# A change to a kernel

A Trainium2 kernel in raw Bass. Each change is traced through the code before it is run; then its result is given, and at the end why.

## The inputs

From the reference program:

~~~python
kernel_name = 'mk_sandwich_d2_jaxref_r8_e1bb50'
~~~

The reference program's inputs, by name, type and shape:

~~~text
L0_attn_data: float32 [2, 1024, 128]
L0_attn_W_qkv: float32 [128, 3072]
L0_attn_b_qkv: float32 [3072]
L0_attn_W_out: float32 [1024, 128]
L0_attn_b_out: float32 [128]
L0_ffn_enc_W: float32 [128, 256]
L0_ffn_enc_b: float32 [256]
L0_ffn_s2c_W: float32 [256, 64]
L0_ffn_s2c_b: float32 [64]
L0_ffn_rW1: float32 [64, 64]
L0_ffn_rb1: float32 [64]
L0_ffn_rW2: float32 [64, 8]
L0_ffn_rb2: float32 [8]
L0_ffn_We1: float32 [8, 64, 128]
L0_ffn_be1: float32 [8, 128]
L0_ffn_We2: float32 [8, 128, 64]
L0_ffn_be2: float32 [8, 64]
L0_ffn_c2s_W: float32 [64, 256]
L0_ffn_c2s_b: float32 [256]
L0_ffn_dec_W: float32 [256, 128]
L0_ffn_dec_b: float32 [128]
L0_ffn_ln_g: float32 [128]
L0_ffn_ln_b: float32 [128]
L1_attn_w_qkv: float32 [384, 128]
L1_attn_b_qkv: float32 [384]
L1_attn_w_o: float32 [128, 128]
L1_attn_b_o: float32 [128]
L1_ffn_Wr: float32 [128, 8]
L1_ffn_W1: float32 [8, 128, 512]
L1_ffn_b1: float32 [8, 512]
L1_ffn_W2: float32 [8, 512, 128]
L1_ffn_b2: float32 [8, 128]
~~~

## The kernel

This version passes the check below. Parts that the changes do not touch are left out, as marked.

~~~python
from contextlib import ExitStack
import concourse.bass as bass
from concourse import mybir
F32 = mybir.dt.float32
F32R = mybir.dt.float32r
BF16 = mybir.dt.bfloat16
ALU = mybir.AluOpType
ACT = mybir.ActivationFunctionType
X = mybir.AxisListType.X
P = 128
EPS = 1e-5
BANK = 512
TILES = BANK // P
LEAST = -3.0e38
HEADS, HD = 16, 64
PAIRS = HEADS // 2
RING = 4
# ... lines 18 to 24 stand in the diff
    if not (isinstance(value, int) and value <= 0):
        eng.wait_ge(sem, value)
class Chain:
    def __init__(self, eng, sem, before=0):
        self.eng, self.sem, self.before, self.n = eng, sem, before, 0
    def link(self, ins):
        ins.then_inc(self.sem, 1)
        self.n += 1
        self.eng.wait_ge(self.sem, self.before + self.n)
def embed(nc, m, s):
    with ExitStack() as ctx:
# ... lines 36 to 39 left out
        turned = [ctx.enter_context(nc.psum_tensor(f"em_turned{c}", [P, BANK], F32)) for c in range(4)]
        block = ctx.enter_context(nc.Block())
        @block.sync
        def _(sp):
            sp.dma_start(m.b_out[:, :], m.inputs["b_out_row"].unsqueeze(1)).then_inc(s["bias_loaded"], 16)
            for c in range(4):
                n, t0 = c // 2, (c % 2) * TILES
                sp.dma_start(m.x[:, c * TILES:(c + 1) * TILES, :],
# ... lines 48 to 58 left out
        def _(dve):
# ... lines 60 to 62 left out
            for c in range(4):
# ... lines 64 to 71 left out
                ch.link(nc.vector.reciprocal(rstd[:, c, :], rstd[:, c, :]))
# ... lines 73 to 76 left out
            for c in range(4):
                dve.wait_ge(s["em_hi"], c + 1)
                cols = slice(c * BANK, (c + 1) * BANK)
                nc.vector.tensor_tensor(m.xT_lo[:, cols], m.xT[:, cols], m.xT_hi[:, cols].bitcast(F32),
                                        ALU.subtract).then_inc(s["em_lo"], 1)
        @block.scalar
        def _(act):
# ... lines 84 to 88 left out
            for c in range(4):
                act.wait_ge(s["em_turned"], c + 1)
                cols = slice(c * BANK, (c + 1) * BANK)
                nc.scalar.copy(m.xT[:, cols], turned[c][:, :])
                nc.scalar.copy(m.xT_hi[:, cols], turned[c][:, :]).then_inc(s["em_hi"], 1)
# ... lines 94 to 101 left out
def attention(nc, m, s):
    with ExitStack() as ctx:
        def sb(name, shape, dt=F32):
            return ctx.enter_context(nc.sbuf_tensor(name, shape, dt))
        w_raw = sb("w_raw", [P, 2, P])
        w_hi = sb("w_hi", [P, 2, P], F32R)
        w_lo = sb("w_lo", [P, 2, P], F32R)
        w_v = sb("w_v", [P, P])
        w_out = sb("w_out", [P, P])
        b_qk = sb("b_qk", [P, 2])
        b_v = sb("b_v", [P, P])
        q_both = [[sb(f"q_both{b}{h}", [P, 1024], F32R) for h in range(2)] for b in range(2)]
        q_shift = [[sb(f"q_shift{b}{h}", [P, 1024], F32R) for h in range(2)] for b in range(2)]
        k_hi = [[sb(f"k_hi{b}{h}", [P, 1024], F32R) for h in range(2)] for b in range(2)]
        k_lo = [[sb(f"k_lo{b}{h}", [P, 1024], F32R) for h in range(2)] for b in range(2)]
        v = [sb(f"v{b}", [P, 8, P]) for b in range(2)]
        probs = [sb(f"probs{h}", [P, RING, 1024]) for h in range(2)]
        key_sum = [[sb(f"key_sum{b}{h}", [P, 1024]) for h in range(2)] for b in range(2)]
# ... lines 120 to 126 stand in the diff
        shared = [ctx.enter_context(nc.psum_tensor(f"shared{b}", [P, BANK], F32)) for b in range(2)]
        HALF = [slice(0, HD), slice(HD, P)]
        OTHER = [HALF[1], HALF[0]]
        SHIFT_ROW = [HD, 0]
        C = [slice(0, BANK), slice(BANK, 2 * BANK)]
        def order_of_uses(prev, nxt):
# ... lines 133 to 148 stand in the diff
                self.before, self.at = before, order_of_uses(prev, nxt)
            def bank(self, *name):
                return self.at[name] % 2
            def earlier(self, *name):
                return self.before + self.at[name] // 2
        PREP, POST = PREP_USES // 2, POST_USES // 2
        prologue = Uses(0, prev=False)
        def uses_in(p, n, first=False, last=False):
            if first:
                return Uses(PREP, prev=False)
            return Uses(2 * PREP + (p * 2 + n - 1) * (PREP + POST), nxt=not last)
        epilogue = Uses(2 * PREP + (2 * PAIRS - 2) * (PREP + POST) + POST, nxt=False)
        W = m.inputs["W_qkv"].rearrange("d (c n) -> d c n", c=3)
        B = m.inputs["b_qkv"].rearrange("(c n) -> n c", c=3)
        block = ctx.enter_context(nc.Block())
        @block.sync
        def _(sp):
            def load_pair(p):
                cols = bass.ts(p, P)
                sp.dma_start(w_raw[:, :, :], W[:, 0:2, cols]).then_inc(s["pair_loaded"], 16)
                sp.dma_start(w_v[:, :], W[:, 2, cols]).then_inc(s["pair_loaded"], 16)
# ... lines 170 to 188 stand in the diff
                wait(pe, s["shared_free"][u.bank(*name)], u.earlier(*name))
# ... lines 190 to 222 stand in the diff
                for c in range(2):
                    out = take(u, f"row{h}", c)
                    for t in range(TILES):
                        j = c * TILES + t
# ... lines 227 to 244 stand in the diff
                    wait(pe, s["raw_out_ready"], p * 2 + n)
                for c in range(2):
# ... lines 247 to 253 stand in the diff
                for c in range(2):
                    out = take(u, "sum", c)
                    for h in range(2):
                        last = nc.tensor.matmul(out[HALF[h], :], m.ones[:, HALF[h]], key_sum[n][h][:, C[c]],
                                                start=True, stop=True)
                    last.then_inc(s["shared_full"][u.bank("sum", c)], 1)
            def project_out(u, p, n):
                pe.wait_ge(s["w_out_loaded"], p * 16 + 16)
                pe.wait_ge(s["normalised"], p * 2 + n + 1)
                for c in range(2):
                    out = take(u, "proj", c)
                    nc.tensor.matmul(out[:, :], w_out[:, :], heads_out[:, C[c]], start=True, stop=True
                                     ).then_inc(s["shared_full"][u.bank("proj", c)], 1)
            def step(p, n, prepared, first=False, last=False):
# ... lines 268 to 304 stand in the diff
            with pe.Fori(1, PAIRS - 1) as p:
                u = step(p, 0, uses_in(p - 1, 1))
# ... lines 307 to 313 stand in the diff
        def _(act):
            def got(u, *name):
                act.wait_ge(s["shared_full"][u.bank(*name)], u.earlier(*name) + 1)
                return shared[u.bank(*name)]
            def leading(u, what, n):
                j = "qk".index(what)
                if what == "q":
                    places = [(q_both[n][0], 0, 0), (q_shift[n][0], 0, 0), (q_both[n][1], 1, 1), (q_shift[n][1], 1, 1)]
                else:
                    places = [(k_hi[n][0], 0, 0), (k_hi[n][0], 1, 0), (k_hi[n][1], 0, 1), (k_hi[n][1], 1, 1)]
                for c in range(2):
                    ps = got(u, what, c)
                    for to, half, h in places:
                        last = nc.scalar.activation(to[HALF[half], C[c]], ps[HALF[h], :], ACT.Identity,
                                                    bias=b_qk[HALF[h], j:j + 1])
                    last.then_inc(s["leading_ready"], 1)
            def shift_rows(u, h, n):
                r = SHIFT_ROW[h]
                for c in range(2):
# ... lines 333 to 338 stand in the diff
                    act.wait_ge(s["scores_ready"][h], st * 8 + kt + 1)
                    if kt >= RING or not first:
                        act.wait_ge(s["weighed"], st * 8 + kt - RING + 1)
                        act.wait_ge(s["keys_added"][h], st * 7 + (max(kt - RING, 1) if kt >= RING else kt + RING - 7))
                    nc.scalar.activation(probs[h][:, kt % RING, :], scores[h][:, :], ACT.Exp,
                                         scale=HD ** -0.5).then_inc(s["exp_done"][h], 1)
            def fetch_out(p, n):
                st = p * 2 + n
                act.wait_ge(s["weighed"], st * 8 + 8)
                wait(act, s["normalised"], st)
                nc.scalar.copy(raw_out[:, :], pv[:, :]).then_inc(s["raw_out_ready"], 1)
            def step(p, n, first=False, last=False):
                u = uses_in(p, n, first, last)
                for kt in range(8):
# ... lines 353 to 365 stand in the diff
            act.wait_ge(s["filled"], 1)
            leading(prologue, "q", 0)
            leading(prologue, "k", 0)
            shift_rows(prologue, 0, 0)
            shift_rows(prologue, 1, 0)
            step(0, 0, first=True)
            step(0, 1)
            with act.Fori(1, PAIRS - 1) as p:
                step(p, 0)
                step(p, 1)
# ... lines 376 to 381 stand in the diff
                dve.wait_ge(s["shared_full"][u.bank(*name)], u.earlier(*name) + 1)
                return shared[u.bank(*name)]
            def done(u, *name):
                dve.wait_ge(s["shared_free"][u.bank(*name)], u.earlier(*name) + 1)
            def remainders(u, what, p, n):
                j = "qk".index(what)
                for c in range(2):
                    ps = got(u, what, c)
                    dve.wait_ge(s["leading_ready"], (p * 2 + n) * 4 + 2 * j + c + 1)
                    for h in range(2):
                        lead = (q_both if what == "q" else k_hi)[n][h][HALF[h], C[c]]
                        to = q_both[n][h][OTHER[h], C[c]] if what == "q" else k_lo[n][h][HALF[h], C[c]]
                        last = nc.vector.scalar_tensor_tensor(out=to, in0=ps[HALF[h], :], scalar=b_qk[HALF[h], j:j + 1],
                                                              in1=lead.bitcast(F32), op0=ALU.add, op1=ALU.subtract)
                    last.then_inc(s["shared_free"][u.bank(what, c)], 1)
            def values(u, n):
                bias = b_v[:, :].unsqueeze(1).broadcast_to([P, TILES, P])
                for j in range(2):
                    ps = got(u, "v", j)
                    nc.vector.tensor_tensor(v[n][:, j * TILES:(j + 1) * TILES, :],
                                            ps[:, :].rearrange("p (t d) -> p t d", t=TILES), bias, ALU.add
                                            ).then_inc(s["shared_free"][u.bank("v", j)], 1)
            def find_maxima(u, slot):
                for i in MAXIMA[slot]:
                    h, qt, kc = i // 16, i % 16 // 2, i % 2
                    ps = got(u, "max", i)
                    nc.vector.tensor_reduce(maxima[:, h, qt, kc:kc + 1], ps[:, :], X, ALU.max
                                            ).then_inc(s["shared_free"][u.bank("max", i)], 1)
                    if i % 16 == 15:
                        done(u, "max", i - 1)
# ... lines 412 to 424 stand in the diff
                for c in range(2):
                    ps = got(u, "proj", c)
                    y = m.yT[:, n * 1024 + c * BANK:n * 1024 + (c + 1) * BANK]
                    nc.vector.tensor_tensor(y, ps[:, :], y, ALU.add).then_inc(s["shared_free"][u.bank("proj", c)], 1)
            def split_weights(p):
                dve.wait_ge(s["pair_loaded"], p * 64 + 64)
                nc.vector.tensor_copy(w_hi[:, :, :], w_raw[:, :, :]).then_inc(s["w_hi_ready"], 1)
                dve.wait_ge(s["w_hi_ready"], p + 1)
                nc.vector.tensor_tensor(w_lo[:, :, :], w_raw[:, :, :], w_hi[:, :, :].bitcast(F32), ALU.subtract
                                        ).then_inc(s["w_split"], 1)
            def step(p, n, first=False, last=False):
# ... lines 436 to 444 stand in the diff
                    if kt == 0:
# ... lines 446 to 455 stand in the diff
            nc.vector.memset(m.yT[:, :], 0.0).then_inc(s["yT_clear"], 1)
            dve.wait_ge(s["yT_clear"], 1)
            nc.vector.tensor_scalar(m.yT[:, :], m.yT[:, :], m.b_out[:, 0:1], None, ALU.add)
            remainders(prologue, "q", 0, 0)
            remainders(prologue, "k", 0, 0)
            values(prologue, 0)
            for slot in MAXIMA:
                find_maxima(prologue, slot)
            step(0, 0, first=True)
            step(0, 1)
            with dve.Fori(1, PAIRS - 1) as p:
                step(p, 0)
# ... lines 468 to 474 stand in the diff
            for b in range(2):
                nc.gpsimd.memset(q_shift[b][0][OTHER[0], :].bitcast(F32), 0.0)
                nc.gpsimd.memset(q_shift[b][1][OTHER[1], :].bitcast(F32), 0.0)
                nc.gpsimd.memset(k_lo[b][0][OTHER[0], :].bitcast(F32), 0.0)
                last = nc.gpsimd.memset(k_lo[b][1][OTHER[1], :].bitcast(F32), 0.0)
            last.then_inc(s["cleared"], 1)
            pool.wait_ge(s["cleared"], 1)
            for b in range(2):
                for h in range(2):
                    r = SHIFT_ROW[h]
                    last = nc.gpsimd.memset(k_lo[b][h][r:r + 1, :].bitcast(F32), 1.0)
            last.then_inc(s["filled"], 1)
            def step(p, n, first=False):
                st = p * 2 + n
                for kt in range(1, 8):
                    for h in range(2):
                        pool.wait_ge(s["exp_done"][h], st * 8 + kt + 1)
                        if kt == 1:
                            if not (first or (isinstance(p, int) and p == 0)):
                                pool.wait_ge(s["normalised"], st - 1)
                            a = probs[h][:, 0, :]
                        else:
                            pool.wait_ge(s["keys_added"][h], st * 7 + kt - 1)
# ... lines 498 to 500 left out
            step(0, 0, first=True)
            step(0, 1)
            with pool.Fori(1, PAIRS) as p:
                step(p, 0)
                step(p, 1)
class Norms:
    def __init__(self, nc, chain, carrier, var_ready, root_ready, eps, stats, mv, rstd, i, each):
        self.nc, self.chain, self.var_ready, self.root_ready, self.eps = nc, chain, var_ready, root_ready, eps
        self.carrier = carrier
        self.stats, self.mv, self.rstd, self.done = stats, mv, rstd, i * each
    def norm(self, src, out):
# ... lines 512 to 520 left out
        self.done = self.done + 1
        dve.wait_ge(self.root_ready, self.done)
        self.chain.link(nc.vector.reciprocal(self.rstd[:, :], self.rstd[:, :]))
# ... lines 524 to 527 left out
    def root(self, act):
        self.done = self.done + 1
        act.wait_ge(self.var_ready, self.done)
# ... lines 531 to 534 left out
def pick_two(nc, ch, t, logits, bias, rank, weights_wanted, weights_ready, value):
# ... lines 536 to 544 left out
    def choose(values, best, chosen):
        ch.link(nc.vector.tensor_reduce(best[:, :], values, X, ALU.max))
        ch.link(nc.vector.tensor_tensor(t.score[:, :, :], values, wide(best), ALU.is_equal))
        ch.link(nc.vector.tensor_tensor(t.score[:, :, :], t.score[:, :, :], ranks, ALU.mult))
        ch.link(nc.vector.tensor_reduce(t.first[:, :], t.score[:, :, :], X, ALU.max))
        ch.link(nc.vector.tensor_tensor(chosen[:, :, :], t.score[:, :, :], wide(t.first), ALU.is_equal))
# ... lines 551 to 563 left out
def gating_buffers(sb, name):
    g = Buffers()
    g.logit, g.score, g.rest, g.chosen1, g.chosen2, g.gates = (
        sb(f"{name}_{what}", [P, TILES, EXPERTS]) for what in ("logit", "score", "rest", "chosen1", "chosen2", "gates"))
    g.best1, g.best2, g.first, g.gap, g.weight1, g.weight2 = (
        sb(f"{name}_{what}", [P, TILES]) for what in ("best1", "best2", "first", "gap", "weight1", "weight2"))
# ... lines 570 to 573 left out
def ffn0(nc, m, s):
    with ExitStack() as ctx:
        def sb(name, shape, dt=F32):
            return ctx.enter_context(nc.sbuf_tensor(name, shape, dt))
# ... lines 578 to 594 left out
        yT = sb("yT_chunk", [P, BANK])
        post = sb("post", [P, TILES, P])
        xn = sb("xn", [P, TILES, P])
        xT_hi, xT_lo = sb("xT_hi_chunk", [P, BANK], F32R), sb("xT_lo_chunk", [P, BANK], F32R)
        spikes = sb("spikes", [P, 2, BANK])
        cont = sb("cont", [P, BANK], F32R)
        router = sb("router", [M0, BANK])
        hidden = [sb(f"hidden{b}", [P, BANK]) for b in range(2)]
        part = sb("part", [P, TILES, M0])
        mixed = sb("mixed", [P, TILES, M0])
        gates_T = sb("gates_T", [EXPERTS, BANK])
        moe = sb("moe", [M0, BANK])
        decoded = sb("decoded", [P, TILES, P])
        xT2 = sb("xT2", [P, BANK])
        stats, mv, rstd = sb("stats0", [P, TILES, 6]), sb("mv0", [P, TILES, 2]), sb("rstd0", [P, TILES])
        g = gating_buffers(sb, "g0")
        def pb(name, shape):
            return ctx.enter_context(nc.psum_tensor(name, shape, F32))
        turned = pb("turned", [P, BANK])
        wide = pb("wide", [P, 2, BANK])
        narrow = pb("narrow", [P, BANK])
        small = pb("small", [P, BANK])
        hid = [pb(f"hid{b}", [P, BANK]) for b in range(2)]
        eout = pb("eout", [P, BANK])
# ... lines 619 to 624 left out
        def _(sp):
            def load(dst, src):
                sp.dma_start(dst, src).then_inc(s["f0_loaded"], 16)
# ... lines 628 to 656 left out
        def _(pe):
# ... lines 658 to 660 left out
            last.then_inc(s["qkv_turned"], 1)
            pe.wait_ge(s["f0_zeros"], 1)
            pe.wait_ge(s["f0_split"], 1)
            pe.wait_ge(s["qkv_T_ready"], 1)
            with pe.Fori(0, CHUNKS) as i:
# ... lines 666 to 691 left out
                for c in range(2):
                    cols = slice(c * P, (c + 1) * P)
# ... lines 694 to 751 left out
        def _(act):
            act.wait_ge(s["qkv_turned"], 1)
            nc.scalar.copy(qkv_T[:, :, :], turned[:, 0:3 * P].rearrange("p (c d) -> p c d", c=3)
                           ).then_inc(s["qkv_T_ready"], 1)
            with act.Fori(0, CHUNKS) as i:
                now = i + 1
                norms = Norms(nc, None, m.carrier, s["f0_var"], s["f0_root"], m.eps, stats, mv, rstd, i, NORMS0)
                nc.scalar.copy(yT[:, :], m.yT[:, bass.ts(i, BANK)]).then_inc(s["f0_yT"], 1)
# ... lines 760 to 762 left out
                nc.scalar.copy(xT_hi[:, :], turned[:, :]).then_inc(s["f0_xT_hi"], 1)
# ... lines 764 to 784 left out
                nc.scalar.copy(gates_T[:, :], small[0:EXPERTS, :]).then_inc(s["f0_gates_T"], 1)
                act.wait_ge(s["f0_moe_sum"], now)
                nc.scalar.copy(moe[:, :], narrow[0:M0, :]).then_inc(s["f0_moe"], 1)
# ... lines 788 to 797 left out
                nc.scalar.copy(xT2[:, :], turned[:, :]).then_inc(s["f0_xT2"], 1)
# ... lines 799 to 870 left out
def linear_attention(nc, m, s):
    with ExitStack() as ctx:
        w_raw = ctx.enter_context(nc.sbuf_tensor("wo_raw", [P, P], F32))
        w_ordered = ctx.enter_context(nc.sbuf_tensor("wo_ordered", [P, P], F32))
        w_T = ctx.enter_context(nc.sbuf_tensor("wo_T", [P, P], F32))
        same_head = ctx.enter_context(nc.sbuf_tensor("same_head", [P, HEADS1], F32))
        vk = ctx.enter_context(nc.sbuf_tensor("vk", [P, 2, P], F32))
        turned = ctx.enter_context(nc.psum_tensor("wo_turned", [P, P], F32))
# ... lines 879 to 882 left out
        def _(sp):
            sp.dma_start(w_raw[:, :], m.inputs["w_o1"]).then_inc(s["wo_loaded"], 16)
        @block.tensor
        def _(pe):
            for b in range(2):
# ... lines 888 to 890 left out
                last.then_inc(s["vk_summed"], 1)
            pe.wait_ge(s["wo_ordered"], 1)
            nc.tensor.transpose(turned[:, :], w_ordered[:, :], m.ident[:, :]).then_inc(s["wo_turned"], 1)
            pe.wait_ge(s["wo_ready"], 1)
            for b in range(2):
                pe.wait_ge(s["vk_masked"], b + 1)
                nc.tensor.matmul(mix[b][:, :], vk[:, b, :], w_T[:, :], start=True, stop=True).then_inc(s["mixed1"], 1)
        @block.scalar
        def _(act):
            act.wait_ge(s["wo_turned"], 1)
            nc.scalar.copy(w_T[:, :], turned[:, :]).then_inc(s["wo_ready"], 1)
        @block.vector
        def _(dve):
            dve.wait_ge(s["wo_loaded"], 16)
            nc.vector.tensor_copy(w_ordered[:, :].rearrange("p (d h) -> p d h", h=HEADS1),
                                  w_raw[:, :].rearrange("p (h d) -> p d h", h=HEADS1)).then_inc(s["wo_ordered"], 1)
            nc.vector.tensor_reduce(same_head[:, :], m.ident[:, :].rearrange("p (d h) -> p h d", h=HEADS1), X, ALU.add
                                    ).then_inc(s["same_head"], 1)
            dve.wait_ge(s["same_head"], 1)
            for b in range(2):
                dve.wait_ge(s["vk_summed"], b + 1)
                nc.vector.tensor_tensor(vk[:, b, :].rearrange("p (d h) -> p d h", h=HEADS1),
                                        vk_sum[b][:, :].rearrange("p (d h) -> p d h", h=HEADS1),
                                        same_head[:, :].unsqueeze(1).broadcast_to([P, DH1, HEADS1]), ALU.mult
                                        ).then_inc(s["vk_masked"], 1)
            for b in range(2):
                dve.wait_ge(s["mixed1"], b + 1)
                for c in range(2):
                    last = nc.vector.tensor_copy(m.mix[:, b * 2 + c, :], mix[b][:, :])
            last.then_inc(s["mix_ready"], 1)
# ... lines 921 to 924 left out
def ffn1(nc, m, s):
    with ExitStack() as ctx:
        def sb(name, shape, dt=F32):
            return ctx.enter_context(nc.sbuf_tensor(name, shape, dt))
# ... lines 929 to 938 left out
        xT = sb("xT1", [P, BANK])
        xT_hi, xT_lo = sb("xT_hi1", [P, BANK], F32R), sb("xT_lo1", [P, BANK], F32R)
        hidden = [sb(f"hidden1_{b}", [P, BANK]) for b in range(HC)]
        part = sb("part1", [P, TILES, P])
        mixed = sb("mixed1", [P, TILES, P])
# ... lines 944 to 946 left out
        def pb(name, shape):
            return ctx.enter_context(nc.psum_tensor(name, shape, F32))
# ... lines 949 to 951 left out
        eout = [pb(f"eout1_{b}", [P, BANK]) for b in range(2)]
# ... lines 953 to 958 left out
        def _(sp):
            for e in range(EXPERTS):
                sp.dma_start(w1_raw[:, e, :], m.inputs["W1"][e]).then_inc(s["w1_loaded"][e], 16)
                sp.dma_start(w2[:, e, :, :], m.inputs["W2"][e].rearrange("(c p) d -> p c d", p=P)).then_inc(s["w1_loaded"][e], 16)
            sp.dma_start(b1[:, :, :], m.inputs["b1"].rearrange("e (c p) -> p e c", p=P)).then_inc(s["f1_loaded"], 16)
            with sp.Fori(0, CHUNKS) as i:
                sp.wait_ge(s["f1_x_out"], i + 1)
                sp.dma_start(m.out_tiles[:, bass.ts(i, TILES), :], m.x[:, bass.ts(i, TILES), :]).then_inc(s["stored"], 16)
            sp.wait_ge(s["stored"], 16 * CHUNKS)
        @block.gpsimd
        def _(pool):
            for dst, src in ((bo[:, :], m.inputs["b_o1"].partition_broadcast(P)), (wr[:, :], m.inputs["Wr"]), (b2[:, :], m.inputs["b2"])):
# ... lines 971 to 973 left out
        def _(pe):
            pe.wait_ge(s["f1_small_loaded"], 48)
            pe.wait_ge(s["f1_loaded"], 16)
            with pe.Fori(0, CHUNKS) as i:
# ... lines 978 to 989 left out
                for t in range(TILES):
                    last = nc.tensor.matmul(logits[:, t, :], xT[:, t * P:(t + 1) * P], wr[:, :], start=True, stop=True)
                last.then_inc(s["f1_logits"], 1)
                def expert_hidden(e, c):
# ... lines 994 to 996 left out
                    cols = slice(c * P, (c + 1) * P)
                    nc.tensor.matmul(hid[c][:, :], w1_hi[:, e, cols], xT_hi[:, :], start=True, stop=False)
                    nc.tensor.matmul(hid[c][:, :], w1_hi[:, e, cols], xT_lo[:, :], start=False, stop=False)
                    nc.tensor.matmul(hid[c][:, :], w1_lo[:, e, cols], xT_hi[:, :], start=False, stop=True
# ... lines 1001 to 1009 left out
                for e in range(EXPERTS):
                    pe.wait_ge(s["w1_split"], e + 1)
# ... lines 1012 to 1028 left out
        def _(act):
            with act.Fori(0, CHUNKS) as i:
                now = i + 1
                norms = Norms(nc, None, m.carrier, s["f1_var"], s["f1_root"], m.eps, stats, mv, rstd, i, NORMS1)
                nc.scalar.copy(qT[:, :], m.qT[:, bass.ts(i, BANK)]).then_inc(s["f1_qT"], 1)
# ... lines 1034 to 1036 left out
                nc.scalar.copy(xT[:, :], turned[:, :])
                nc.scalar.copy(xT_hi[:, :], turned[:, :]).then_inc(s["f1_xT_hi"], 1)
# ... lines 1039 to 1048 left out
                nc.scalar.copy(gates_T[:, :], small[0:EXPERTS, :]).then_inc(s["f1_gates_T"], 1)
                norms.root(act)
        @block.vector
        def _(dve):
            for e in range(EXPERTS):
                dve.wait_ge(s["w1_loaded"][e], 32)
                nc.vector.tensor_copy(w1_hi[:, e, :], w1_raw[:, e, :]).then_inc(s["w1_hi_ready"], 1)
                dve.wait_ge(s["w1_hi_ready"], e + 1)
                nc.vector.tensor_tensor(w1_lo[:, e, :], w1_raw[:, e, :], w1_hi[:, e, :].bitcast(F32), ALU.subtract
                                        ).then_inc(s["w1_split"], 1)
            with dve.Fori(0, CHUNKS) as i:
# ... lines 1060 to 1071 left out
                nc.vector.tensor_tensor(xT_lo[:, :], turned[:, :], xT_hi[:, :].bitcast(F32), ALU.subtract
# ... lines 1073 to 1076 left out
                for e in range(EXPERTS):
                    gate = g.gates[:, :, e:e + 1].broadcast_to([P, TILES, P])
                    dve.wait_ge(s["f1_eout"], i * (EXPERTS * HC) + (e + 1) * HC)
                    to = part if e else mixed
                    nc.vector.tensor_tensor(to[:, :, :], eout_t[e % 2], gate, ALU.mult).then_inc(s["f1_part"], 1)
                    if e:
                        dve.wait_ge(s["f1_part"], i * EXPERTS + (e + 1))
                        ch.link(nc.vector.tensor_tensor(mixed[:, :, :], mixed[:, :, :], part[:, :, :], ALU.add))
# ... lines 1085 to 1094 left out
          "L1_attn_w_qkv", "L1_attn_b_qkv", "L1_attn_w_o", "L1_attn_b_o",
          "L1_ffn_Wr", "L1_ffn_W1", "L1_ffn_b1", "L1_ffn_W2", "L1_ffn_b2"]
SHORT = ["data", "W_qkv", "b_qkv", "W_out", "b_out_row", "enc_W", "enc_b", "s2c_W", "s2c_b", "rW1", "rb1", "rW2", "rb2",
         "We1", "be1", "We2", "be2", "c2s_W", "c2s_b", "dec_W", "dec_b", "ln_g", "ln_b",
         "w_qkv1", "b_qkv1", "w_o1", "b_o1", "Wr", "W1", "b1", "W2", "b2"]
SEMAPHORES = """
bias_loaded cleared em_dve em_hi em_lo em_sqrt em_turned em_var em_xn eps_ready f0_cont f0_cont_hi f0_cont_lo
f0_dec f0_dec_sum f0_decoded f0_dve f0_enc f0_enc2 f0_eout f0_gap f0_gates f0_gates_T f0_gates_turned
f0_hidden f0_hidden_sum f0_kv f0_kv_read f0_loaded f0_logits f0_mixed f0_moe f0_moe_sum f0_part f0_q f0_qT
f0_root f0_router f0_spikes f0_spikes2 f0_split f0_tanh f0_var f0_w_hi f0_weights f0_x2_turned f0_xT2 f0_xT_hi
# ... lines 1105 to 1113 stand in the diff
    m = Buffers()
    m.inputs = inputs
    m.out_tiles = out.rearrange("n (t p) d -> p (n t) d", p=P)
    with ExitStack() as ctx:
        def sb(name, shape, dt=F32):
            return ctx.enter_context(nc.sbuf_tensor(name, shape, dt))
        ctx.enter_context(nc.allow_non_contiguous_dma(reason="biases as columns"))
        s = {name: ctx.enter_context(nc.semaphore(name)) for name in SEMAPHORES}
        for name, count in SEMAPHORE_LISTS.items():
            s[name] = [ctx.enter_context(nc.semaphore(f"{name}{i}")) for i in range(count)]
        m.x = sb("x", [P, 16, P])
        m.xT = sb("xT", [P, 2048])
        m.xT_hi = sb("xT_hi", [P, 2048], F32R)
        m.xT_lo = sb("xT_lo", [P, 2048], F32R)
# ... lines 1128 to 1130 left out
        m.qT = m.xT
# ... lines 1132 to 1139 left out
def kernel(**inputs):
# ... lines 1141 to 1145 left out
    for name, short in zip(INPUTS, SHORT):
        a = _np.ascontiguousarray(inputs[name])
        arrays[f"in_{name}_dram"] = a
        args[short] = nc.dram_tensor(f"in_{name}_dram", a.shape, mybir.dt.from_np(a.dtype), kind="ExternalInput").ap()
    out = nc.dram_tensor("out_dram", (2, 1024, P), F32, kind="ExternalOutput").ap()
# ... lines 1151 to 1153 left out
~~~

## The check

Each version is built for the chip and then run in the instruction-level simulator with its race detector on. The run must end, and the outputs must be finite and agree with the reference within bounds. A version can fail by a data race, a semaphore race, a deadlock, NaN or inf, wrong values, a read of memory that it has not written, or a refusal by the build. The simulator fills memory that was never written with NaN and refuses most reads of bytes that still belong to an earlier tile. The race detector takes semaphore waits and drains, with what follows from them, as order. Queue order serves between TensorE's matmuls and transposes, except in the row-tile case below; on another engine it does not order a compute instruction's write after an earlier compute instruction's read, whatever the distance. It also counts as data races, when nothing orders them, two engines on one PSUM bank and 32-partition quadrant, reads included; two matmuls from different row tiles of one tiling mode into one bank and quadrant; and two Pool instructions in which different Q7 cores both read or both write the same 16 partitions, the cores being counted from each operand's start partition. A wait on an engine's compute instruction covers its earlier compute instructions. Most reads of SBUF or PSUM bytes last written under another tensor's name are refused, padding included.

## Change 1, to the kernel above

~~~diff
--- before.py
+++ after.py
@@ -18,7 +18,8 @@
 PREP_USES = 42
 POST_USES = 4
 STEP_USES = PREP_USES + POST_USES
-MAXIMA = {2: range(0, 4), 3: range(4, 11), 4: range(11, 18), 5: range(18, 25), 6: range(25, 32)}
+PIECES = 8
+MAXIMA = {3: range(0, 8), 4: range(8, 16), 5: range(16, 24), 6: range(24, 32)}
 class Buffers:
     pass
 def wait(eng, sem, value):
@@ -120,7 +121,11 @@
         maxima = sb("maxima", [P, 2, 8, 2])
         neg_max = sb("neg_max", [P, 2, 8], BF16)
         raw_out = sb("raw_out", [P, 1024])
+        row_sum = sb("row_sum", [P, 1024])
+        sum_cols = sb("sum_cols", [P, 2, 8])
+        inv_cols = sb("inv_cols", [P, 2, 8])
         inv_sum = sb("inv_sum", [P, 1024])
+        inv_dram = nc.dram_tensor("inv_sums", [2, 2, 1024], F32, kind="Internal").ap()
         heads_out = sb("heads_out", [P, 1024])
         scores = [ctx.enter_context(nc.psum_tensor(f"scores{h}", [P, 1024], F32)) for h in range(2)]
         pv = ctx.enter_context(nc.psum_tensor("pv", [P, 1024], F32))
@@ -133,16 +138,15 @@
             order = []
             if nxt:
                 order += [("q", 0), ("q", 1), ("k", 0), ("k", 1), ("v", 0), ("v", 1)]
-                order += [("max", i) for i in MAXIMA[2]]
             if prev:
                 order += [("sum", 0), ("sum", 1)]
             if nxt:
-                order += [("max", i) for i in MAXIMA[3]]
+                order += [("max", i) for slot in (3, 4, 5) for i in MAXIMA[slot]] + [("row0", 0), ("row0", 1)]
+                order += [("max", i) for i in MAXIMA[6]]
             if prev:
                 order += [("proj", 0), ("proj", 1)]
             if nxt:
-                order += [("max", i) for slot in (4, 5) for i in MAXIMA[slot]] + [("row0", 0), ("row0", 1)]
-                order += [("max", i) for i in MAXIMA[6]] + [("row1", 0), ("row1", 1)]
+                order += [("row1", 0), ("row1", 1)]
             return {name: k for k, name in enumerate(order)}
         class Uses:
             def __init__(self, before, prev=True, nxt=True):
@@ -170,19 +174,43 @@
                 sp.dma_start(b_qk[:, :], B[cols, 0:2]).then_inc(s["pair_loaded"], 16)
                 sp.dma_start(b_v[:, :], m.inputs["b_qkv"][bass.ds(p * P + 2 * HEADS * HD, P)].partition_broadcast(P)
                              ).then_inc(s["pair_loaded"], 16)
-            def pair(p, first=False, last=False):
+            def next_pair(p, first=False):
                 u = uses_in(p, 0, first=first)
-                if not last:
-                    sp.wait_ge(s["shared_free"][u.bank("v", 1)], u.earlier("v", 1) + 1)
-                    load_pair(p + 1)
+                sp.wait_ge(s["shared_free"][u.bank("v", 1)], u.earlier("v", 1) + 1)
+                load_pair(p + 1)
+            def out_weights(p, first=False):
                 if not first:
+                    u = uses_in(p, 0)
                     sp.wait_ge(s["shared_free"][u.bank("proj", 1)], u.earlier("proj", 1) + 1)
                 sp.dma_start(w_out[:, :], m.inputs["W_out"][bass.ts(p, P), :]).then_inc(s["w_out_loaded"], 16)
+            def invert(p, n, u):
+                st = p * 2 + n
+                for c in range(2):
+                    sp.wait_ge(s["shared_free"][u.bank("sum", c)], u.earlier("sum", c) + 1)
+                for h in range(2):
+                    sp.dma_start(sum_cols[:, h, :], row_sum[h * HD:h * HD + 1, :].rearrange("o (p j) -> (o p) j", j=8)
+                                 ).then_inc(s["sum_cols_ready"], 16)
+                sp.wait_ge(s["inverted"], st + 1)
+                sp.dma_start(inv_dram[n].rearrange("h (p j) -> p h j", j=8), inv_cols[:, :, :]
+                             ).then_inc(s["inv_stored"], 16)
+                sp.wait_ge(s["inv_stored"], st * 16 + 16)
+                wait(sp, s["normalised"], st)
+                for h in range(2):
+                    sp.dma_start(inv_sum[HALF[h], :], inv_dram[n, h].partition_broadcast(HD)
+                                 ).then_inc(s["inv_sum_ready"], 16)
             load_pair(0)
-            pair(0, first=True)
+            out_weights(0, first=True)
+            next_pair(0, first=True)
+            invert(0, 0, uses_in(0, 1))
             with sp.Fori(1, PAIRS - 1) as p:
-                pair(p)
-            pair(PAIRS - 1, last=True)
+                next_pair(p)
+                invert(p - 1, 1, uses_in(p, 0))
+                out_weights(p)
+                invert(p, 0, uses_in(p, 1))
+            invert(PAIRS - 2, 1, uses_in(PAIRS - 1, 0))
+            out_weights(PAIRS - 1)
+            invert(PAIRS - 1, 0, uses_in(PAIRS - 1, 1, last=True))
+            invert(PAIRS - 1, 1, epilogue)
         @block.tensor
         def _(pe):
             def take(u, *name):
@@ -190,33 +218,33 @@
                 return shared[u.bank(*name)]
             def read(u, *name):
                 pe.wait_ge(s["shared_free"][u.bank(*name)], u.earlier(*name) + 1)
-            def project_qk(u, what, p, n):
+            def project_qk(u, what, c, p, n):
                 j = "qk".index(what)
                 pe.wait_ge(s["w_split"], p + 1)
-                for c in range(2):
-                    out = take(u, what, c)
-                    cols = slice(n * 1024 + c * BANK, n * 1024 + (c + 1) * BANK)
-                    nc.tensor.matmul(out[:, :], w_hi[:, j, :], m.xT_hi[:, cols], start=True, stop=False)
-                    nc.tensor.matmul(out[:, :], w_hi[:, j, :], m.xT_lo[:, cols], start=False, stop=False)
-                    nc.tensor.matmul(out[:, :], w_lo[:, j, :], m.xT_hi[:, cols], start=False, stop=True
-                                     ).then_inc(s["shared_full"][u.bank(what, c)], 1)
-            def project_v(u, n):
-                for j in range(2):
-                    out = take(u, "v", j)
-                    for t in range(TILES):
-                        tok = n * 1024 + (j * TILES + t) * P
-                        last = nc.tensor.matmul(out[:, t * P:(t + 1) * P], m.xT[:, tok:tok + P], w_v[:, :],
-                                                start=True, stop=True)
-                    last.then_inc(s["shared_full"][u.bank("v", j)], 1)
-            def find_maxima(u, slot, n):
-                if slot == 2:
+                out = take(u, what, c)
+                cols = slice(n * 1024 + c * BANK, n * 1024 + (c + 1) * BANK)
+                nc.tensor.matmul(out[:, :], w_hi[:, j, :], m.xT_hi[:, cols], start=True, stop=False)
+                nc.tensor.matmul(out[:, :], w_hi[:, j, :], m.xT_lo[:, cols], start=False, stop=False)
+                nc.tensor.matmul(out[:, :], w_lo[:, j, :], m.xT_hi[:, cols], start=False, stop=True
+                                 ).then_inc(s["shared_full"][u.bank(what, c)], 1)
+            def project_v(u, j, n):
+                out = take(u, "v", j)
+                for t in range(TILES):
+                    tok = n * 1024 + (j * TILES + t) * P
+                    last = nc.tensor.matmul(out[:, t * P:(t + 1) * P], m.xT[:, tok:tok + P], w_v[:, :],
+                                            start=True, stop=True)
+                last.then_inc(s["shared_full"][u.bank("v", j)], 1)
+            def find_maxima(u, slot, place, n):
+                if slot not in MAXIMA:
+                    return
+                if slot == 3 and place == 0:
                     for c in range(2):
                         read(u, "k", c)
-                for i in MAXIMA[slot]:
-                    h, qt, kc = i // 16, i % 16 // 2, i % 2
-                    out = take(u, "max", i)
-                    nc.tensor.matmul(out[:, :], q_both[n][h][:, qt * P:(qt + 1) * P], k_hi[n][h][:, C[kc]],
-                                     start=True, stop=True).then_inc(s["shared_full"][u.bank("max", i)], 1)
+                i = MAXIMA[slot][place]
+                h, qt, kc = i // 16, i % 16 // 2, i % 2
+                out = take(u, "max", i)
+                nc.tensor.matmul(out[:, :], q_both[n][h][:, qt * P:(qt + 1) * P], k_hi[n][h][:, C[kc]],
+                                 start=True, stop=True).then_inc(s["shared_full"][u.bank("max", i)], 1)
             def shift_row(u, h, p, n):
                 pe.wait_ge(s["neg_max_ready"], (p * 2 + n) * 2 + h + 1)
                 r = SHIFT_ROW[h]
@@ -227,18 +255,19 @@
                         last = nc.tensor.matmul(out[r:r + 1, t * P:(t + 1) * P], neg_max[:, h, j:j + 1],
                                                 m.ident_bf[:, :], start=True, stop=True)
                     last.then_inc(s["shared_full"][u.bank(f"row{h}", c)], 1)
-            def score(p, n, kt, prepared):
-                for h in range(2):
-                    if kt == 0:
-                        for c in range(2):
-                            read(prepared, f"row{h}", c)
-                    wait(pe, s["exp_done"][h], (p * 2 + n) * 8 + kt)
-                    for w, q, start in ((k_hi, q_both, True), (k_lo, q_shift, False)):
-                        for c in range(2):
-                            last = nc.tensor.matmul(scores[h][:, C[c]], w[n][h][:, kt * P:(kt + 1) * P],
-                                                    q[n][h][:, C[c]], start=start, stop=not start)
-                    last.then_inc(s["scores_ready"][h], 1)
-            def weigh(p, n, kt):
+            def score(p, n, kt, h, prepared, between):
+                if kt == 0:
+                    for c in range(2):
+                        read(prepared, f"row{h}", c)
+                wait(pe, s["exp_done"][h], (p * 2 + n) * 8 + kt)
+                for part, (w, q, start) in enumerate(((k_hi, q_both, True), (k_lo, q_shift, False))):
+                    for c in range(2):
+                        last = nc.tensor.matmul(scores[h][:, C[c]], w[n][h][:, kt * P:(kt + 1) * P],
+                                                q[n][h][:, C[c]], start=start, stop=not start)
+                    if part == 1:
+                        last.then_inc(s["scores_ready"][h], 1)
+                    between(h * 2 + part)
+            def weigh(p, n, kt, between):
                 for h in range(2):
                     pe.wait_ge(s["exp_done"][h], (p * 2 + n) * 8 + kt + 1)
                 if kt == 0:
@@ -247,7 +276,10 @@
                     for h in range(2):
                         last = nc.tensor.matmul(pv[HALF[h], C[c]], v[n][:, kt, HALF[h]],
                                                 probs[h][:, kt % RING, C[c]], start=kt == 0, stop=kt == 7)
-                last.then_inc(s["weighed"], 1)
+                    if c == 1:
+                        last.then_inc(s["weighed"], 1)
+                    between(4 + 2 * c)
+                    between(5 + 2 * c)
             def sum_rows(u, p, n):
                 for h in range(2):
                     pe.wait_ge(s["keys_added"][h], (p * 2 + n + 1) * 7)
@@ -268,37 +300,43 @@
                 u = uses_in(p, n, first, last)
                 before, after = (p - 1 + n, 1 - n), (p + n, 1 - n)
                 for kt in range(8):
-                    score(p, n, kt, prepared)
+                    def between(place):
+                        if not last:
+                            find_maxima(u, kt, place, after[1])
+                    if kt == 6 and not last:
+                        shift_row(u, 0, *after)
+                    score(p, n, kt, 0, prepared, between)
+                    if kt < 2 and not last:
+                        project_qk(u, "qk"[kt], 0, *after)
+                    if kt == 2 and not last:
+                        project_v(u, 0, after[1])
+                    score(p, n, kt, 1, prepared, between)
+                    if kt == 2 and not last:
+                        project_v(u, 1, after[1])
                     if kt > 0:
-                        weigh(p, n, kt - 1)
+                        weigh(p, n, kt - 1, between)
                     elif not first:
-                        weigh(*before, 7)
-                    if kt == 3 and not first:
+                        weigh(*before, 7, between)
+                    if kt < 2 and not last:
+                        project_qk(u, "qk"[kt], 1, *after)
+                    if kt == 2 and not first:
                         sum_rows(u, *before)
-                    if kt == 4 and not first:
+                    if kt == 7 and not first:
                         project_out(u, *before)
-                    if last:
-                        continue
-                    if kt == 0:
-                        project_qk(u, "q", *after)
-                    if kt == 1:
-                        project_qk(u, "k", *after)
-                        project_v(u, after[1])
-                    if kt in MAXIMA:
-                        find_maxima(u, kt, after[1])
-                    if kt == 5:
-                        shift_row(u, 0, *after)
-                    if kt == 7:
+                    if kt == 7 and not last:
                         shift_row(u, 1, *after)
                 return u
             pe.wait_ge(s["filled"], 1)
-            project_qk(prologue, "q", 0, 0)
-            project_qk(prologue, "k", 0, 0)
-            project_v(prologue, 0)
-            for slot in (2, 3, 4, 5):
-                find_maxima(prologue, slot, 0)
-            shift_row(prologue, 0, 0, 0)
-            find_maxima(prologue, 6, 0)
+            for what in "qk":
+                for c in range(2):
+                    project_qk(prologue, what, c, 0, 0)
+            for j in range(2):
+                project_v(prologue, j, 0)
+            for slot in MAXIMA:
+                if slot == 6:
+                    shift_row(prologue, 0, 0, 0)
+                for place in range(PIECES):
+                    find_maxima(prologue, slot, place, 0)
             shift_row(prologue, 1, 0, 0)
             u = step(0, 0, prologue, first=True)
             step(0, 1, u)
@@ -307,7 +345,7 @@
                 step(p, 1, u)
             u = step(PAIRS - 1, 0, uses_in(PAIRS - 2, 1))
             step(PAIRS - 1, 1, u, last=True)
-            weigh(PAIRS - 1, 1, 7)
+            weigh(PAIRS - 1, 1, 7, lambda place: None)
             sum_rows(epilogue, PAIRS - 1, 1)
             project_out(epilogue, PAIRS - 1, 1)
         @block.scalar
@@ -333,6 +371,11 @@
                     ps = got(u, f"row{h}", c)
                     nc.scalar.copy(q_shift[n][h][r:r + 1, C[c]], ps[r:r + 1, :]
                                    ).then_inc(s["shared_free"][u.bank(f"row{h}", c)], 1)
+            def fetch_sums(u, p, n):
+                wait(act, s["sum_cols_ready"], (p * 2 + n) * 32)
+                for c in range(2):
+                    ps = got(u, "sum", c)
+                    nc.scalar.copy(row_sum[:, C[c]], ps[:, :]).then_inc(s["shared_free"][u.bank("sum", c)], 1)
             def exponentials(p, n, kt, first):
                 st = p * 2 + n
                 for h in range(2):
@@ -353,13 +396,15 @@
                     exponentials(p, n, kt, first)
                     if kt == 0 and not first:
                         fetch_out(p - 1 + n, 1 - n)
+                    if kt == 2 and not first:
+                        fetch_sums(u, p - 1 + n, 1 - n)
                     if last:
                         continue
                     if kt == 0:
                         leading(u, "q", 1 - n)
                     if kt == 1:
                         leading(u, "k", 1 - n)
-                    if kt == 5:
+                    if kt == 6:
                         shift_rows(u, 0, 1 - n)
                     if kt == 7:
                         shift_rows(u, 1, 1 - n)
@@ -376,6 +421,7 @@
             step(PAIRS - 1, 0)
             step(PAIRS - 1, 1, last=True)
             fetch_out(PAIRS - 1, 1)
+            fetch_sums(epilogue, PAIRS - 1, 1)
         @block.vector
         def _(dve):
             def got(u, *name):
@@ -412,13 +458,15 @@
                         done(u, "max", i)
                         nc.vector.tensor_reduce(neg_max[:, h, :], maxima[:, h, :, :], X, ALU.max, negate=True
                                                 ).then_inc(s["neg_max_ready"], 1)
-            def normalise(u, p, n):
-                for c in range(2):
-                    ps = got(u, "sum", c)
-                    nc.vector.reciprocal(inv_sum[:, C[c]], ps[:, :]).then_inc(s["shared_free"][u.bank("sum", c)], 1)
-                for c in range(2):
-                    done(u, "sum", c)
-                dve.wait_ge(s["raw_out_ready"], p * 2 + n + 1)
+            def invert(p, n):
+                st = p * 2 + n
+                dve.wait_ge(s["sum_cols_ready"], st * 32 + 32)
+                wait(dve, s["inv_stored"], st * 16)
+                nc.vector.reciprocal(inv_cols[:, :, :], sum_cols[:, :, :]).then_inc(s["inverted"], 1)
+            def normalise(p, n):
+                st = p * 2 + n
+                dve.wait_ge(s["inv_sum_ready"], st * 32 + 32)
+                dve.wait_ge(s["raw_out_ready"], st + 1)
                 nc.vector.tensor_tensor(heads_out[:, :], raw_out[:, :], inv_sum[:, :], ALU.mult
                                         ).then_inc(s["normalised"], 1)
             def add_projection(u, n):
@@ -436,9 +484,13 @@
                 u = uses_in(p, n, first, last)
                 before, after = (p - 1 + n, 1 - n), (p + n, 1 - n)
                 for kt in range(8):
-                    if kt == 3 and not first:
-                        normalise(u, *before)
                     if kt == 4 and not first:
+                        invert(*before)
+                    if kt in MAXIMA and not last:
+                        find_maxima(u, kt)
+                    if kt == 6 and not first:
+                        normalise(*before)
+                    if kt == 7 and not first:
                         add_projection(u, before[1])
                     if last:
                         continue
@@ -446,10 +498,9 @@
                         remainders(u, "q", *after)
                     if kt == 1:
                         remainders(u, "k", *after)
+                    if kt == 2:
                         values(u, after[1])
-                    if kt in MAXIMA:
-                        find_maxima(u, kt)
-                    if kt == 5 and n == 0 and not (isinstance(p, int) and p == PAIRS - 1):
+                    if kt == 7 and n == 0 and not (isinstance(p, int) and p == PAIRS - 1):
                         split_weights(p + 1)
             split_weights(0)
             dve.wait_ge(s["bias_loaded"], 16)
@@ -468,7 +519,8 @@
                 step(p, 1)
             step(PAIRS - 1, 0)
             step(PAIRS - 1, 1, last=True)
-            normalise(epilogue, PAIRS - 1, 1)
+            invert(PAIRS - 1, 1)
+            normalise(PAIRS - 1, 1)
             add_projection(epilogue, 1)
         @block.gpsimd
         def _(pool):
@@ -1105,9 +1157,9 @@
 f0_xT_lo f0_x_turned f0_xn f0_xn2 f0_yT f0_y_turned f0_zeros f1_attended f1_bias f1_dve f1_eout f1_gap
 f1_gates f1_gates_T f1_gates_turned f1_hidden f1_hidden_sum f1_loaded f1_logits f1_part f1_qT f1_root
 f1_small_loaded f1_var f1_weights f1_xT_hi f1_xT_lo f1_x_out f1_x_turned f1_xn filled ident0 ident_ready
-leading_ready mix_ready mixed1 neg_max_ready normalised pair_loaded qkv_T_ready qkv_turned raw_out_ready
-same_head stored vk_masked vk_summed w1_hi_ready w1_split w_hi_ready w_out_loaded w_split weighed wo_loaded
-wo_ordered wo_ready wo_turned yT_clear
+inv_stored inv_sum_ready inverted leading_ready mix_ready mixed1 neg_max_ready normalised pair_loaded
+qkv_T_ready qkv_turned raw_out_ready same_head stored sum_cols_ready vk_masked vk_summed w1_hi_ready w1_split
+w_hi_ready w_out_loaded w_split weighed wo_loaded wo_ordered wo_ready wo_turned yT_clear
 """.split()
 SEMAPHORE_LISTS = {'x_loaded': 4, 'shared_free': 2, 'shared_full': 2, 'exp_done': 2, 'scores_ready': 2, 'keys_added': 2, 'w1_loaded': 8}
 def build(nc, inputs, out):
~~~

### Trace

1. The hunks in order.
   - Constants: `PIECES = 8`; `MAXIMA` becomes slots 3 to 6 with eight indices each.
   - Buffers: new `row_sum`, `sum_cols`, `inv_cols` and the DRAM tensor `inv_dram`.
   - `order_of_uses`: sum follows v, maxima 0..23 follow, then row0, maxima 24..31, proj, row1.
   - Sync queue: `pair` splits into `next_pair`, `out_weights` and `invert`.
   - PE: projections are split by half; maxima are issued singly through `between`, inside `score` and `weigh`.
   - PE `step`: `shift_row(u, 0)` goes to the head of kt 6, the sums to kt 2, proj to kt 7.
   - ACT: `fetch_sums` at kt 2; `shift_rows(u, 0)` at kt 6.
   - DVE: `invert` at kt 4, `normalise` at kt 6, projection at kt 7, values at kt 2.
   - Four semaphore names are added: `inv_stored`, `inv_sum_ready`, `inverted`, `sum_cols_ready`.

2. Counts. Preparation uses 6 (q, k, v) + 32 maxima + 4 rows = 42, which is `PREP_USES`. Sum and proj make 4. In an ordinary step q..v stand at 0..5, sum at 6..7, maxima 0..23 at 8..31, row0 at 32..33, maxima 24..31 at 34..41, proj at 42..43, row1 at 44..45. Every group has even length, so bank parity holds. In the first step, without sums, max 0 is at 6, row0 at 30..31 and max 24 at 32.

3. Does the PE issue in that order? kt 0 gives q0, q1; kt 1 gives k0, k1; kt 2 gives v0, v1, sum. Kt 3 to 5 give eight maxima each: places 0..3 in the two scores, 4..7 in `weigh`. Kt 6 gives row0 and then 24..31; kt 7 gives proj and row1. The order agrees with the table.

4. Base values. `uses_in(0, 0, first=True)` starts at 21 uses per bank and holds 21 more, so `uses_in(0, 1)` must start at 42; `2 * PREP + 0` is 42. The epilogue is 42 + 14 * 23 + 2, following two last-step uses per bank. The counts close.

5. Are early projections a hazard? Matmul q c0 now comes before `weigh(*before, 7, between)`. ACT then overwrites `q_both[1-n]` and `q_shift[1-n]`, while that weigh reads `v` and `probs`. The last readers of the overwritten buffers are the previous step's scores, which stand earlier in the PE queue than the projection whose `shared_full` ACT waits for. `v[1-n]` is written only after the kt 2 projection, later than that weigh. This closes.

6. Kt 0 to 2 liveness in step (0, 0). The k c0 matmul needs q c0 freed by `remainders`, which needs `leading` on ACT after the kt 0 exponentials. Both kt 0 scores were issued before kt 1, so ACT gets there. V0 needs k c0 free; ACT reaches `leading(u, "k", ...)` after the kt 1 exponentials, whose scores also exist. No block arises here.

7. Kt 3, place 0: max 0 on bank 0 needs the preceding use of that bank freed. In the first step this is v0, freed by DVE `values` at kt 2. In later steps it is sum 0, freed by `fetch_sums` after the kt 2 exponentials, whose scores were already issued. The interleaving inside `score` is harmless here because the freed item does not need the score being computed. Kt 4 and 5 wait only on maxima read by DVE.

8. Kt 6 has a different predecessor. Does max 24 wait for something that depends on the same score? PE lines: `shift_row(u, 0, *after)`, then `score(p, n, kt, 0, prepared, between)`. In the first step row0 c0 is position 30 on bank 0, and max 24 is position 32 on bank 0. `take` waits for `u.earlier("max", 24)` = 21 + 16 = 37 frees. Positions 0, 2, ..., 30 are sixteen uses, so the 37th free is that of row0 c0.
   Position 30 is freed only by ACT in `shift_rows`, through `.then_inc(s["shared_free"][u.bank(f"row{h}", c)], 1)`. For this step ACT makes that call under `if kt == 6:`, after `exponentials(p, n, kt, first)` in the same trip.

9. What does `exponentials(0, 0, 6, True)` need? For h = 0 it does `act.wait_ge(s["scores_ready"][h], st * 8 + kt + 1)`, which is 7. PE kt 0..5 supplies six increments. The seventh is attached under `if part == 1: last.then_inc(...)`. In `score`, part 0 issues two matmuls and then calls `between(0)`, which issues max 24 before part 1 exists in the queue.
   - PE is therefore at `shared_free[0] >= 37`, ahead of part 1 of score kt 6, h = 0.
   - ACT is at `scores_ready[0] >= 7`, ahead of `shift_rows(u, 0, 1)`.
   Each needs the other's later instruction. PE matmuls and waits follow queue order; the Trainium skill describes only LDWEIGHTS being pulled ahead, and ScalarE's queue as strict FIFO.

10. Can another increment supply the 37th free? DVE increments `shared_free[0]` for q, k, v and the even maxima. It has read maxima up to 22, which gives 15 frees in this step, the total being 36. Its next `got` is max 24, which PE has not issued. The sync queue increments no `shared_free`. Nothing breaks the cycle.

11. Does the prologue hit it first? There PE issues row0 and then max 24, but ACT calls `shift_rows(prologue, 0, 0)` directly after the two `leading` calls, with no exponential between. The prologue gets through.

12. Remaining places, briefly. The sum chain is row_sum, `sum_cols_ready`, `inverted`, `inv_stored`, `inv_sum_ready`. Reuse of `row_sum` waits for `sum_cols_ready` at st * 32, `inv_cols` for `inv_stored` at st * 16, and `inv_sum` for `normalised` at st. The two DMAs sharing one semaphore are awaited only at their full total of 32. These waits order the chain. The DRAM write is awaited at `st * 16 + 16` before the read-back.
    The source view `"o (p j) -> (o p) j"` of one SBUF row is a doubt: the Trainium skill's DMA page says the partition comes from dim 0 only, and how the merge with a size-1 dim is expressed is not printed. It first executes in step (0, 1), after the cycle of step (0, 0); a refusal at build time remains possible. SBUF growth is 4 KiB plus 128 bytes per partition; the full total cannot be formed.

13. Weighing. The cycle of steps 8 to 10 is certain on every schedule, in the very first step's kt 6, before any sum is inverted. The only competitor is a build refusal of the row view. The forecast is that PE and ACT stop waiting on each other: a deadlock.

Verdict before the run: it deadlocks (chance of passing: 3 in 100).

### Result

The version was refused by the build.

~~~text
AssertionError: Cannot rearrange SBTensorHandle or PSumTensorHandle across different partitions
  line 1188, in build: attention(nc, m, s)
  line 168, in attention: @block.sync
  line 204, in _: invert(0, 0, uses_in(0, 1))
  line 191, in invert: sp.dma_start(sum_cols[:, h, :], row_sum[h * HD:h * HD + 1, :].rearrange("o (p j) -> (o p) j", j=8)
~~~

## Trying a fix

The message refuses one view: inside `invert`, `row_sum[h * HD:h * HD + 1, :].rearrange("o (p j) -> (o p) j", j=8)` asks that 128 groups of 8 elements, all in one SBUF partition, become the leading dimension, thus 128 partitions. Step 12 named this doubt. Change 1 added the line. `inv_dram[n].rearrange(...)` splits a DRAM tensor and needs no such cure. The repair must supply the regrouping on the DRAM side: store each row whole, wait for both stores, then load the 128 by 8 view.
Steps 8 to 10 hold too: PE stops at `shared_free[0] >= 37` and ACT at `scores_ready[0] >= 7`. ACT must therefore call `shift_rows(u, 0, 1 - n)` before the exponentials of kt 6; PE already issues row0 ahead of that score, and the placing of the maxima stays.

~~~diff
--- before.py
+++ after.py
@@ -126,4 +126,5 @@
         inv_cols = sb("inv_cols", [P, 2, 8])
         inv_sum = sb("inv_sum", [P, 1024])
+        sum_dram = nc.dram_tensor("row_sums", [2, 2, 1024], F32, kind="Internal").ap()
         inv_dram = nc.dram_tensor("inv_sums", [2, 2, 1024], F32, kind="Internal").ap()
         heads_out = sb("heads_out", [P, 1024])
@@ -189,5 +190,8 @@
                     sp.wait_ge(s["shared_free"][u.bank("sum", c)], u.earlier("sum", c) + 1)
                 for h in range(2):
-                    sp.dma_start(sum_cols[:, h, :], row_sum[h * HD:h * HD + 1, :].rearrange("o (p j) -> (o p) j", j=8)
+                    sp.dma_start(sum_dram[n][h:h + 1, :], row_sum[h * HD:h * HD + 1, :]).then_inc(s["sums_stored"], 16)
+                sp.wait_ge(s["sums_stored"], st * 32 + 32)
+                for h in range(2):
+                    sp.dma_start(sum_cols[:, h, :], sum_dram[n, h].rearrange("(p j) -> p j", j=8)
                                  ).then_inc(s["sum_cols_ready"], 16)
                 sp.wait_ge(s["inverted"], st + 1)
@@ -394,4 +398,6 @@
                 u = uses_in(p, n, first, last)
                 for kt in range(8):
+                    if kt == 6 and not last:
+                        shift_rows(u, 0, 1 - n)
                     exponentials(p, n, kt, first)
                     if kt == 0 and not first:
@@ -405,6 +411,4 @@
                     if kt == 1:
                         leading(u, "k", 1 - n)
-                    if kt == 6:
-                        shift_rows(u, 0, 1 - n)
                     if kt == 7:
                         shift_rows(u, 1, 1 - n)
@@ -1158,5 +1162,5 @@
 f1_gates f1_gates_T f1_gates_turned f1_hidden f1_hidden_sum f1_loaded f1_logits f1_part f1_qT f1_root
 f1_small_loaded f1_var f1_weights f1_xT_hi f1_xT_lo f1_x_out f1_x_turned f1_xn filled ident0 ident_ready
-inv_stored inv_sum_ready inverted leading_ready mix_ready mixed1 neg_max_ready normalised pair_loaded
+inv_stored inv_sum_ready inverted leading_ready mix_ready mixed1 neg_max_ready normalised pair_loaded sums_stored
 qkv_T_ready qkv_turned raw_out_ready same_head stored sum_cols_ready vk_masked vk_summed w1_hi_ready w1_split
 w_hi_ready w_out_loaded w_split weighed wo_loaded wo_ordered wo_ready wo_turned yT_clear
~~~

SBUF is now sliced only by whole rows, and DRAM carries the regrouping. `sums_stored` reaches 32 per step before the loads, while `sum_cols_ready` keeps its 32, so the later waits stand. Reuse of `sum_dram` follows `inverted`. Moving the row0 copies ahead of the kt 6 exponentials removes the cycle, since row0 depends on scores only up to kt 5. The remaining risk is another refused view or a race unseen so far; a pass is more likely than not. Chance of passing: 77 in 100.

The patched version passed the check.

The run confirms that both edits together pass; the patched version was not run on a chip. The patch cures the refused view and the cycle, though no run tested either hunk alone. It gives up the direct `row_sum` to `sum_cols` copy and puts row0 copies ahead of ACT's kt 6 exponentials. "ACT must therefore call" overstates: delaying the `between` calls for max 24 to max 27 past both kt 6 scores would also break the cycle. "The repair must supply the regrouping on the DRAM side" overstates too: a separate DMA for each group of eight would need no such view. "SBUF is now sliced only by whole rows" holds for the `row_sum` source; `sum_cols[:, h, :]`, for one, is a slice of columns.

## Why change 1 failed

The rule is the builder's: a rearrangement of a slice of an `SBTensorHandle` or `PSumTensorHandle`, as the message names them, may not put free elements into the partition dimension, even when the slice holds one partition. The SBUF page of the Trainium skill agrees in substance: an operand's partitions come from dim 0 alone. Before the change DVE took the reciprocal straight from PSUM, and no row of sums was spread over partitions.

The cycle has its own rule: a queue may not wait, before an instruction, for something that depends on that instruction. Before the change `score` issued both parts with nothing between them, and `shift_row(u, 0, *after)` came after the kt 5 scores, with its ACT copies after the kt 5 exponentials.

The trace in hindsight. Step 12 went wrong, and step 13 ranked by it. It named the dim 0 rule, then placed the view after the cycle because it "first executes in step (0, 1)". A build refusal precedes every simulated event, so trip order could not rank it. The slice `h * HD:h * HD + 1` and the output axis `(o p)` already show 128 leading entries drawn from one partition.

The deadlock in steps 8 to 10 recounts correctly: 21 + 16 = 37 frees before max 24, row0 c0 being the 37th, and `scores_ready[0]` needing 7 while six are issued. The patched version removes that cycle by moving `shift_rows`. Its pass is consistent with the finding, but no run shows the deadlock.

To carry over. When a change adds a `rearrange` on an SBUF or PSUM slice, check whether any output axis merges the partition axis with a free one, even at partition size 1. Rank such a build-time doubt ahead of any deadlock that only a run would meet.
